# Reordering of the query-copy and query-preset steps in ScalarE's slot and of the statistics, score and value-sum steps in VectorE's slot

A Trainium2 kernel in raw Bass, reviewed for correctness before it was run.

## The reference

~~~python
import numpy as np
import jax
import jax.numpy as jnp
def _softmax(x, axis=-1):
    return jax.nn.softmax(x, axis=axis)
def _gelu(x):
    return jax.nn.gelu(x, approximate=True)
def _silu(x):
    return jax.nn.silu(x)
def _sigmoid(x):
    return jax.nn.sigmoid(x)
def _layernorm(x, axis=-1, eps=1e-05):
    m = jnp.mean(x, axis=axis, keepdims=True)
    v = jnp.var(x, axis=axis, keepdims=True)
    return (x - m) / jnp.sqrt(v + eps)
def _scatter_add(tgt, idx, src, axis=0):
    return tgt.at[idx].add(src)
def _segment_sum(src, seg, n):
    return jax.ops.segment_sum(src, seg, n)
kernel_name = 'mk_prb_d1_jaxref_r2_6b548a'
def setup_inputs(seed: int=0):
    np.random.seed(seed)
    _w = jnp.asarray
    def _L0_attn_setup():
        import jax, jax.numpy as jnp
        import numpy as np
        N, B, C = (144, 64, 512)
        H = 16
        P_PER_TASK = 4
        NUM_TASKS = 7
        def _prompt_mask(n, p, num_tasks, dtype):
            P = (num_tasks + 1) * p
            r = jnp.arange(n)[:, None]
            c = jnp.arange(n)[None, :]
            blocked = (c < P) & ~((r < P) & (r >= c // p * p))
            return jnp.where(blocked, -jnp.inf, 0.0).astype(dtype)
        key = jax.random.key(seed)
        k1, k2, k3 = jax.random.split(key, 3)
        x = jax.random.normal(k1, (N, B, C), dtype=jnp.float32)
        Wqkv = jax.random.normal(k2, (3 * C, C), dtype=jnp.float32) * 0.02
        bqkv = jnp.zeros((3 * C,), dtype=jnp.float32)
        Wproj = jax.random.normal(k3, (C, C), dtype=jnp.float32) * 0.02
        bproj = jnp.zeros((C,), dtype=jnp.float32)
        return {'x': x, 'Wqkv': Wqkv, 'bqkv': bqkv, 'Wproj': Wproj, 'bproj': bproj}
    _L0_attn_in = _L0_attn_setup()
    def _L0_ffn_setup():
        import jax, jax.numpy as jnp
        import numpy as np
        FP8_MAX = 448.0
        SCALE = 1.0
        _FP8_DTYPE = getattr(jnp, 'float8_e4m3fn', jnp.float16)
        def quantize_e4m3(t, scale):
            return jnp.clip(t / scale, -FP8_MAX, FP8_MAX).astype(_FP8_DTYPE)
        key = jax.random.key(seed)
        kx, kw = jax.random.split(key)
        B, N, C, F = (8, 2048, 512, 512)
        x = jax.random.normal(kx, (B, N, C), dtype=jnp.float32)
        weight = jax.random.normal(kw, (F, C), dtype=jnp.float32) * 0.02
        bias = jnp.zeros((F,), dtype=jnp.float32)
        return {'x': x, 'weight': weight, 'bias': bias}
    _L0_ffn_in = _L0_ffn_setup()
    _d = {'L0_attn_x': _L0_attn_in['x'], 'L0_attn_Wqkv': _L0_attn_in['Wqkv'], 'L0_attn_bqkv': _L0_attn_in['bqkv'], 'L0_attn_Wproj': _L0_attn_in['Wproj'], 'L0_attn_bproj': _L0_attn_in['bproj'], 'L0_ffn_weight': _L0_ffn_in['weight'], 'L0_ffn_bias': _L0_ffn_in['bias']}
    _x0 = _d['L0_attn_x']
    _d['L0_attn_x'] = jax.random.normal(jax.random.fold_in(jax.random.key(seed), 1), (8, 2048, 512), dtype=_x0.dtype)
    del _x0
    return _d
def reference(L0_attn_x, L0_attn_Wqkv, L0_attn_bqkv, L0_attn_Wproj, L0_attn_bproj, L0_ffn_weight, L0_ffn_bias):
    def _L0_attn_ref(x, Wqkv, bqkv, Wproj, bproj):
        import jax, jax.numpy as jnp
        import numpy as np
        N, B, C = (144, 64, 512)
        H = 16
        P_PER_TASK = 4
        NUM_TASKS = 7
        def _prompt_mask(n, p, num_tasks, dtype):
            P = (num_tasks + 1) * p
            r = jnp.arange(n)[:, None]
            c = jnp.arange(n)[None, :]
            blocked = (c < P) & ~((r < P) & (r >= c // p * p))
            return jnp.where(blocked, -jnp.inf, 0.0).astype(dtype)
        n, b, ch = x.shape
        hd = ch // H
        scale = hd ** (-0.5)
        qkv = x @ Wqkv.T + bqkv
        q, k, v = jnp.split(qkv, 3, axis=-1)
        to_heads = lambda t: t.reshape(n, b * H, hd).transpose(1, 0, 2)
        q, k, v = (to_heads(q), to_heads(k), to_heads(v))
        mask = _prompt_mask(n, P_PER_TASK, NUM_TASKS, x.dtype)
        scores = mask + scale * jnp.einsum('bnd,bmd->bnm', q, k)
        attn = jax.nn.softmax(scores, axis=-1)
        out = jnp.einsum('bnm,bmd->bnd', attn, v)
        out = out.transpose(1, 0, 2).reshape(n, b, ch)
        return out @ Wproj.T + bproj
    def _L0_ffn_ref(x, weight, bias):
        import jax, jax.numpy as jnp
        import numpy as np
        FP8_MAX = 448.0
        SCALE = 1.0
        _FP8_DTYPE = getattr(jnp, 'float8_e4m3fn', jnp.float16)
        def quantize_e4m3(t, scale):
            return jnp.clip(t / scale, -FP8_MAX, FP8_MAX).astype(_FP8_DTYPE)
        B, N, C = x.shape
        x2d = x.reshape(B * N, C)
        x_mat = quantize_e4m3(x2d, SCALE).astype(jnp.float16)
        w_mat = quantize_e4m3(weight, SCALE).astype(jnp.float16)
        out2d = (x_mat @ w_mat.T).astype(jnp.float32) * (SCALE * SCALE)
        out2d = out2d + bias
        return out2d.reshape(B, N, -1)
    x = L0_attn_x
    xn = _layernorm(x, axis=-1)
    x = x + _L0_attn_ref(xn, L0_attn_Wqkv, L0_attn_bqkv, L0_attn_Wproj, L0_attn_bproj) + _L0_ffn_ref(xn, L0_ffn_weight, L0_ffn_bias)
    return x
_drawn_inputs = setup_inputs
def setup_inputs(seed=0):
    import zlib
    import numpy as np
    out = dict(_drawn_inputs(seed))
    spreads = {'L0_attn_bqkv': (0.0, 0.1), 'L0_attn_bproj': (0.0, 0.1), 'L0_ffn_bias': (0.0, 0.1)}
    factors = {}
    for name, (base, spread) in spreads.items():
        noise = np.random.default_rng([zlib.crc32(name.encode()), seed]).standard_normal(out[name].shape)
        drawn = base * np.exp(spread * noise) if base else spread * noise
        out[name] = jnp.asarray(drawn.astype(out[name].dtype))
    for name, factor in factors.items():
        out[name] = (out[name] * factor).astype(out[name].dtype)
    return out
~~~

## The kernel before

This version passed the check below.

Parts that the change does not touch are left out, as marked.

~~~python
from contextlib import ExitStack
import concourse.bass as bass
from concourse import mybir
F32 = mybir.dt.float32
F16 = mybir.dt.float16
BF16 = mybir.dt.bfloat16
FP8 = mybir.dt.float8e4
I32 = mybir.dt.int32
ALU = mybir.AluOpType
ACT = mybir.ActivationFunctionType
AX_X = mybir.AxisListType.X
AX_XY = mybir.AxisListType.XY
P = 128
N = 8
B = 2048
C = 512
H = 16
D = C // H
KC = C // P
QKV = 3 * C
EPS = 1e-5
PROMPT = 4
TILES = N * B // P
PAIR = 2 * N
QUAD = 4 * C
UNITS = 12
FP8_MAX = 448.0
CHIP_FP8_MAX = 240.0
L_STATS, L_CENTRE, L_NORM, L_FP8, L_KV, L_Q, L_FIRST, L_QK, L_SHIFT, L_SOFT, L_PV, L_SUM, L_RES, L_SPLIT, L_LIN, \
    L_BIAS, L_PROJ = 1, 2, 3, 4, 5, 6, 8, 9, 10, 11, 12, 13, 13, 14, 15, 15, 16
XT, XT8, OT, PRODS = 4, 12, 2, 4
def units_before(n):
    g, r = n // N, n % N
    return UNITS * g + r + max(0, r - 4)
def keys_of(n):
    return PROMPT if n % N < PROMPT else N
def key_units(n):
    return [(units_before(n) + q, 4 * q) for q in range(1 if n % N < PROMPT else 2)]
def heavy_count(i, n):
    return i * N + (n // N) * 4 + max(0, n % N - 3)
def last_unit(n):
# ... lines 42 to 51 left out
ENDING = TILES + 6
SUMMED = (TILES - 7, TILES - 6, TILES - 5, TILES - 3, TILES - 1)
SHARED = (TILES - 3, TILES - 2)
IN_TURN = (TILES - 9, TILES - 8, TILES - 7, TILES - 6, TILES - 5, TILES - 3, TILES - 4, TILES - 1, TILES - 2)
FIRST_LATE = TILES - 8
LATE_XS = TILES - 4
BIASED = ENDING - L_PROJ
# ... lines 59 to 68 left out
def at(i, j, first_slot):
    return isinstance(i, int) and (i, j) == (0, first_slot)
def run_slots(eng, slot):
    for j in range(PAIR):
# ... lines 73 to 78 left out
def attention_and_fp8_linear(nc, x, Wqkv, bqkv, Wproj, bproj, Wffn, bffn, out):
    x_v = x.rearrange("n (i two b) c -> n i two b c", two=2, b=P)
    out_v = out.rearrange("n (i two b) c -> n i two b c", two=2, b=P)
    out_bias = nc.dram_tensor("out_bias", [P, 2, C], F32, kind="Internal").ap()
    with ExitStack() as ctx:
        def sb(name, shape, dt):
            return ctx.enter_context(nc.sbuf_tensor(name, shape, dt))
        def bank(name):
            return ctx.enter_context(nc.psum_tensor(name, [P, 512], F32))
        def sem(name):
            return ctx.enter_context(nc.semaphore(name))
# ... lines 90 to 113 left out
        xs = sb("xs", [P, 4, C], F32)
        stats = sb("stats", [P, 6], F32)
        mean_var = sb("mean_var", [P, 2, 2], F32)
        minus_mean = sb("minus_mean", [P, 1], F32)
        var_eps = sb("var_eps", [P, 1], F32)
# ... lines 119 to 127 left out
        prod_qk = sb("prod_qk", [P, 5, C], F32)
        q_first = sb("q_first", [P, C], F32)
        scores = sb("scores", [P, 2, H, N], F32)
        row_max = sb("row_max", [P, 2, H], F32)
# ... lines 132 to 141 left out
        k_ps, v_ps, lin_ps, proj_ps = (bank(n) for n in ("k_ps", "v_ps", "lin_ps", "proj_ps"))
        q_ps = tuple(bank(f"q_ps{k}") for k in range(4))
        wqk_nat = kv[:, 4096:8192].rearrange("p (j c) -> p j c", c=C)
        wv_nat = kv[:, 12288:14336].rearrange("p (j c) -> p j c", c=C)
# ... lines 146 to 204 left out
        stats_ready = sem("stats_ready")
        mean_var_ready = sem("mean_var_ready")
        minus_mean_ready = sem("minus_mean_ready")
        centred_ready = sem("centred_ready")
# ... lines 209 to 213 left out
        k_preset, q_preset, proj_preset = (sem(n) for n in ("k_preset", "q_preset", "proj_preset"))
        q_summed, k_summed, v_summed, lin_summed = (
            sem(n) for n in ("q_summed", "k_summed", "v_summed", "lin_summed"))
        k_kept, v_kept, lin_rounded = (sem(n) for n in ("k_kept", "v_kept", "lin_rounded"))
        qk_multiplied = sem("qk_multiplied")
        q_copied = sem("q_copied")
        first_key_multiplied = sem("first_key_multiplied")
        qk_reduced = sem("qk_reduced")
        max_ready = sem("max_ready")
# ... lines 223 to 239 left out
        def late_bank(t):
            return {0: proj_ps, 1: q_ps[0], 2: q_ps[1], 3: q_ps[2]}[(late_turn(t) - 1) % 4] if t >= FIRST_LATE else proj_ps
        def sum_bank(t):
            return (k_ps, v_ps)[(summed_turn(t) - 1) % 2]
# ... lines 244 to 254 left out
        def second_p(t):
            at = 4 * H * SHARED.index(t)
            return q_ps[3][:, at:at + 4 * H].rearrange("p (h m) -> p h m", m=4)
        minus_ident = x16[:, 0, 0:P]
        banks = (lin_ps, proj_ps, k_ps, v_ps, *q_ps)
        KEYS, VALUES, QUERIES, PROJ = range(4)
        w_loaded = (wk_loaded, wv_loaded, wq_loaded, wproj_loaded)
        PART_BANKS = (lin_ps, proj_ps, v_ps, q_ps[0], q_ps[1], q_ps[2], lin_ps, proj_ps,
                      q_ps[0], q_ps[1], q_ps[2], lin_ps, lin_ps, proj_ps, lin_ps, proj_ps)
        PART_AFTER = {6: 0, 7: 1, 8: 3, 9: 4, 10: 5, 11: 6, 12: 11, 13: 7, 14: 12, 15: 13}
        SCALE_OF = (0, 0, 1, 2)
        TOP_BANKS = (q_ps[3], q_ps[3], lin_ps)
# ... lines 267 to 281 left out
        def _(sp):
# ... lines 283 to 295 left out
            def slot(i, j):
                if live(i, j, 0) and i * PAIR + j >= 4:
                    n = j
                    after(sp, x_lo_ready, tile_count(i, n - 4))
# ... lines 300 to 322 left out
                if live(i, j, L_NORM):
                    n = j - L_NORM
                    after(sp, x_lo_ready, tile_count(i, n))
                    sp.sem_inc(x_lo_seen, 1)
                    after(sp, q_summed, tile_count(i, n - XT))
                    sp.sem_inc(xT_free_seen, 1)
                    sp.dma_start_transpose(xT[:, n % XT, :, :], x16[:, n % 2, :]).then_inc(xT_moved[n % XT], 16)
# ... lines 330 to 386 left out
        def _(pool):
# ... lines 388 to 421 left out
            def probabilities(i, n, keys):
# ... lines 423 to 425 left out
                else:
                    after(pool, pv_multiplied, unit_count(i, last_unit(n - 2)))
                after(pool, last_key_multiplied, min(heavy_count(i, n - 2), heavy_count(0, TILES - N - 1)))
                nc.gpsimd.tensor_tensor(probs[:, n % 2, :, 0:keys], exps[:, n % 4, :, 0:keys],
                                        inv_sum[:, n % 4, :].unsqueeze(2).broadcast_to([P, H, keys]),
                                        ALU.mult).then_inc(probs_ready, 1)
            def shift(i, n):
                keys = keys_of(n)
                after(pool, max_ready, tile_count(i, n))
                after(pool, exps_ready, tile_count(i, n - 2))
# ... lines 436 to 442 left out
            def first_key(i, n):
                after(pool, q_copied, heavy_count(i, n))
                row, key = (0, 0) if n % 2 == 0 else (4, 3)
                after(pool, k_kept, tile_count(i, N * (n // N) + key))
                after(pool, qk_reduced, unit_count(i, last_unit(n - 2)))
                nc.gpsimd.tensor_tensor(prod_qk[:, row, :], q_first[:, :], k_all[:, (n // N) % 2, key, :],
                                        ALU.mult).then_inc(first_key_multiplied, 1)
            def add_residual(i, n):
                after(pool, proj_scaled, tile_count(i, n))
# ... lines 452 to 472 left out
            def slot(i, j):
# ... lines 474 to 487 left out
                if live(i, j, L_PV):
                    n = j - L_PV
                    probabilities(i, n, keys_of(n))
                    products(i, n, *key_units(n)[0])
                if live(i, j, L_SHIFT):
                    shift(i, j - L_SHIFT)
                if live(i, j, L_BIAS) and (j - L_BIAS) % 2 == 0 and tile(i, j - L_BIAS) < BIASED:
                    add_bias(i, j - L_BIAS)
                if live(i, j, L_SPLIT):
# ... lines 497 to 508 left out
                if live(i, j, L_PV):
                    n = j - L_PV
                    for unit in key_units(n)[1:]:
                        products(i, n, *unit)
                if live(i, j, L_FIRST) and keys_of(j - L_FIRST) == N:
                    first_key(i, j - L_FIRST)
                if live(i, j, L_PROJ):
                    add_residual(i, j - L_PROJ)
            def late_products(t, q):
# ... lines 518 to 523 left out
                if t >= TILES - 2:
                    pool.wait_ge(qk_multiplied, units_before(TILES - N))
                    pool.wait_ge(first_key_multiplied, heavy_count(0, TILES - N - 1))
                    pool.wait_ge(pv_multiplied, units_before(TILES - N))
                elif u - PRODS < units_before(SUMMED[0]):
# ... lines 529 to 564 left out
        def _(act):
            def high_parts(first, last):
                for w in range(first, last):
                    hi, _, c, col, what = part_place(w)
                    act.wait_ge(scales_ready, SCALE_OF[what] + 1)
                    act.wait_ge(w_transposed, w + 1)
                    nc.scalar.activation(hi[:, c, col:col + 512], PART_BANKS[w][:, :], ACT.Copy,
                                         scale=scale_at(what)).then_inc(w_hi_ready, 1)
            def preset_k():
                nc.scalar.activation(k_ps[:, :], k_bias[:, :], ACT.Copy).then_inc(k_preset, 1)
            def last_key_products(i, n, first, last):
                u = key_units(n)[1][0]
                after(act, probs_ready, tile_count(i, n))
                after(act, v_kept, tile_count(i, N * (n // N) + N - 1))
                after(act, pv_summed, unit_count(i, u - PRODS))
                for h in range(first, last):
                    step = nc.scalar.activation(prod_pv[:, u % PRODS, :].rearrange("p (c m) -> p c m", m=4)[:, h * D:(h + 1) * D, 3],
                                                v_all[:, (n // N) % 2, h * D:(h + 1) * D, N - 1], ACT.Copy,
                                                scale=probs[:, n % 2, h, N - 1:N])
                if last == H:
                    step.then_inc(last_key_multiplied, 1)
            def preset_q(i, n):
                after(act, qk_multiplied, unit_count(i, last_unit(n - 4)))
                if i * PAIR + n == 0:
                    act.wait_ge(q_bias_ready, 1)
                    act.wait_ge(banks_opened, 2)
                nc.scalar.activation(q_ps[n % 4][:, :], q_bias[:, :], ACT.Copy).then_inc(q_preset, 1)
            def slot(i, j):
                if at(i, j, 4):
                    high_parts(0, KC)
                    act.wait_ge(k_bias_ready, 1)
                    act.wait_ge(banks_opened, 1)
                    preset_k()
                    high_parts(KC, 2 * KC)
                if at(i, j, 7):
                    high_parts(3 * KC, 3 * KC + 2)
                if at(i, j, 8):
                    high_parts(3 * KC + 2, 4 * KC)
                if live(i, j, L_SOFT):
                    n = j - L_SOFT
                    keys = keys_of(n)
                    after(act, shifted_ready, tile_count(i, n))
                    after(act, probs_ready, tile_count(i, n - 4))
                    nc.scalar.activation(exps[:, n % 4, :, 0:keys], shifted[:, n % 2, :, 0:keys], ACT.Exp,
                                         scale=exp_scale[:, 0:1]).then_inc(exps_ready, 1)
                if live(i, j, L_FIRST) and keys_of(j - L_FIRST) == N:
                    n = j - L_FIRST
                    after(act, q_summed, tile_count(i, n))
                    after(act, first_key_multiplied, heavy_count(i, n - 1))
                    nc.scalar.activation(q_first[:, :], q_ps[n % 4][:, :], ACT.Copy).then_inc(q_copied, 1)
                if live(i, j, L_Q):
                    preset_q(i, j - L_Q)
                if live(i, j, L_CENTRE):
                    n = j - L_CENTRE
                    r = n % 2
                    after(act, mean_var_ready, tile_count(i, n))
                    after(act, rstd_ready, tile_count(i, n - 1))
                    nc.scalar.activation(var_eps[:, :], mean_var[:, r, 1:2], ACT.Copy, bias=EPS).then_inc(var_ready, 1)
                    after(act, centred_ready, tile_count(i, n - 1))
                    nc.scalar.activation(minus_mean[:, :], mean_var[:, r, 0:1], ACT.Copy,
                                         scale=-1.0).then_inc(minus_mean_ready, 1)
                if live(i, j, L_SPLIT):
                    n = j - L_SPLIT
                    after(act, pv_summed, unit_count(i, last_unit(n)))
                    after(act, oT_moved[n % OT], 16 * (ring_count(i, n, OT) - 1))
                    after(act, oT_moved[(n - 2) % OT], 16 * ring_count(i, n - 2, OT))
                    nc.scalar.activation(o16[:, n % 2, 0:C], o_nat[:, n % 2, :], ACT.Copy).then_inc(o_hi_ready, 1)
                if live(i, j, L_NORM):
                    n = j - L_NORM
                    after(act, centred_ready, tile_count(i, n))
                    after(act, rstd_ready, tile_count(i, n))
                    nc.scalar.activation(xn[:, n % 4, :], xn[:, n % 4, :], ACT.Copy,
                                         scale=rstd[:, n % 2, :]).then_inc(xn_ready, 1)
                if live(i, j, L_CENTRE):
                    n = j - L_CENTRE
                    after(act, minus_mean_ready, tile_count(i, n))
                    nc.scalar.activation(xn[:, n % 4, :], xn[:, n % 4, :], ACT.Identity,
                                         bias=minus_mean[:, 0:1]).then_inc(centred_ready, 1)
                if live(i, j, L_NORM):
                    n = j - L_NORM
                    after(act, xn_ready, tile_count(i, n))
                    after(act, xT_moved[(n - 2) % XT], 16 * ring_count(i, n - 2, XT))
                    after(act, xT8_moved[n % 2], 16 * (ring_count(i, n, 2) - 1))
                    nc.scalar.activation(x16[:, n % 2, 0:C], xn[:, n % 4, :], ACT.Copy)
                    nc.scalar.activation(x8[:, n % 2, :], xn[:, n % 4, :], ACT.Copy,
                                         saturate=False).then_inc(x_hi_q_ready, 1)
                if live(i, j, L_PROJ):
                    n = j - L_PROJ
                    after(act, proj_summed, tile_count(i, n))
                    after(act, y_added[n % 2], 16 * (ring_count(i, n, 2) - 1))
                    nc.scalar.activation(projected[:, n % 2, :], proj_ps[:, :], ACT.Copy,
                                         scale=out_scale[:, 0:1]).then_inc(proj_scaled, 1)
                if live(i, j, L_LIN):
                    n = j - L_LIN
                    after(act, lin_summed, tile_count(i, n))
                    after(act, proj_preset, tile_count(i, n - 1))
                    nc.scalar.activation(linear16[:, :], lin_ps[:, :], ACT.Copy).then_inc(lin_rounded, 1)
                    if at(i, j, L_LIN):
                        act.wait_ge(v_bias_projected, 1)
                        act.wait_ge(out_bias_summed, 1)
                    after(act, lin_rounded, tile_count(i, n))
                    after(act, proj_scaled, tile_count(i, n - 1))
                    nc.scalar.activation(proj_ps[:, :], linear16[:, :], ACT.Copy,
                                         scale=out_unscale[:, 0:1]).then_inc(proj_preset, 1)
                if live(i, j, L_PV) and keys_of(j - L_PV) == N:
                    last_key_products(i, j - L_PV, 0, H // 2)
                if live(i, j, L_KV):
                    n = j - L_KV
                    g = n // N
                    after(act, k_summed, tile_count(i, n))
                    after(act, qk_multiplied, unit_count(i, UNITS * (g - 1) - 1))
                    nc.scalar.activation(k_all[:, g % 2, n % N, :], k_ps[:, :], ACT.Copy).then_inc(k_kept, 1)
                if live(i, j, L_KV) and live(i, j + 1, L_KV):
                    after(act, k_kept, tile_count(i, j - L_KV))
                    preset_k()
                if live(i, j, L_PV) and keys_of(j - L_PV) == N:
                    last_key_products(i, j - L_PV, H // 2, H)
                if at(i, j, L_KV):
                    high_parts(2 * KC, 3 * KC)
                if live(i, j, L_KV):
                    n = j - L_KV
                    g = n // N
                    after(act, v_summed, tile_count(i, n))
                    after(act, pv_multiplied, unit_count(i, UNITS * (g - 1) - 1))
                    nc.scalar.activation(v_all[:, g % 2, :, n % N], v_ps[:, :], ACT.Copy).then_inc(v_kept, 1)
            def exponentials(t, shifted_sem, count):
                keys = keys_of(t)
                act.wait_ge(shifted_sem, count)
                act.wait_ge(probs_ready, t - 4 + 1)
                nc.scalar.activation(exps[:, t % 4, :, 0:keys], shifted[:, t % 2, :, 0:keys], ACT.Exp,
                                     scale=exp_scale[:, 0:1]).then_inc(exps_ready, 1)
            def copy_query(t):
                act.wait_ge(q_summed, t + 1)
                act.wait_ge(first_key_multiplied, heavy_count(0, t - 1))
                nc.scalar.activation(q_first[:, :], q_ps[t % 4][:, :], ACT.Copy).then_inc(q_copied, 1)
            def split_o(t, summed, turned):
                h = late_half(t)
                act.wait_ge(pv_summed, summed)
                act.wait_ge(oT_moved[h], 16 * turned)
                nc.scalar.activation(o16[:, h, 0:C], o_nat[:, h, :], ACT.Copy).then_inc(o_hi_ready, 1)
            def scale_projected(t):
                act.wait_ge(proj_summed, t + 1)
                act.wait_ge(y_added[t % 2], 16 * (ring_count(0, t, 2) - 1))
                nc.scalar.activation(projected[:, t % 2, :], proj_ps[:, :], ACT.Copy,
                                     scale=out_scale[:, 0:1]).then_inc(proj_scaled, 1)
            def round_linear(t):
                act.wait_ge(lin_summed, turn(t))
                act.wait_ge(proj_preset, turn(t) - 1)
                nc.scalar.activation(linear16[:, :], lin_ps[:, :], ACT.Copy).then_inc(lin_rounded, 1)
            def preset_late(t):
                act.wait_ge(lin_rounded, turn(t))
# ... lines 716 to 719 left out
                else:
                    act.wait_ge(late_y_ready, late_turn(t) - 4)
                nc.scalar.activation(late_bank(t)[:, :], linear16[:, :], ACT.Copy,
                                     scale=out_unscale[:, 0:1]).then_inc(proj_preset, 1)
            def high_of_turned(t):
                act.wait_ge(o_turned_sum, summed_turn(t))
                act.wait_ge(q_summed, TILES)
                if t - XT in SUMMED:
                    act.wait_ge(proj_summed, turn(t - XT))
                nc.scalar.activation(late_oT(t)[:, 0:KC, :].rearrange("p c b -> p (c b)"), sum_bank(t)[:, :],
                                     ACT.Copy).then_inc(late_hi_ready, 1)
            def low_of_turned(t):
                act.wait_ge(o_rest_ready, summed_turn(t))
                nc.scalar.activation(late_oT(t)[:, KC:2 * KC, :].rearrange("p c b -> p (c b)"), sum_bank(t)[:, :],
                                     ACT.Copy).then_inc(late_lo_ready, 1)
            def ending():
                t = TILES
# ... lines 737 to 739 left out
                act.wait_ge(xT_moved[(t - 2) % XT], 16 * ring_count(0, t - 2, XT))
                nc.scalar.activation(minus_ident, ident[:, :], ACT.Copy, scale=-1.0).then_inc(minus_ident_ready, 1)
                round_linear(t - 9)
                scale_projected(t - 10)
# ... lines 744 to 781 left out
        def _(pe):
# ... lines 783 to 815 left out
            def split_products(acc, t, w_hi, w_lo, col, first=True):
                parts = [(c, w, c) for c in range(KC) for w in (w_hi, w_lo)] + [(KC + c, w_hi, c) for c in range(KC)]
                for k, (tc, w, c) in enumerate(parts):
                    last = nc.tensor.matmul(acc[:, :], t[:, tc, :], w[:, c, col:col + 512],
                                            start=first and k == 0, stop=k == len(parts) - 1,
                                            skip_group_check=not first)
                return last
# ... lines 823 to 827 left out
            def slot(i, j):
# ... lines 829 to 841 left out
                if live(i, j, L_PROJ):
# ... lines 843 to 846 left out
                    split_products(proj_ps, oT[:, n % OT, :, :], wproj_hi, wproj_lo, 0, first=False).then_inc(proj_summed, 1)
                if live(i, j, L_LIN) and not live(i, j, L_PROJ):
                    wait_for_lin(i, j)
                if live(i, j, L_LIN):
# ... lines 851 to 856 left out
                if live(i, j, L_KV):
# ... lines 858 to 862 left out
                    if at(i, j, L_KV):
# ... lines 864 to 866 left out
                        spread_scale(1)
                    if at(i, j, L_Q):
                        pe.wait_ge(w_ready, 3 * KC)
                        open_banks(*q_ps)
                    after(pe, v_kept, tile_count(i, n - 1))
                    split_products(v_ps, t, wqkv_hi, wqkv_lo, 2 * C).then_inc(v_summed, 1)
                if live(i, j, L_Q):
                    n = j - L_Q
                    after(pe, q_preset, tile_count(i, n))
                    split_products(q_ps[n % 4], xT[:, n % XT, :, :], wqkv_hi, wqkv_lo, 0,
                                   first=False).then_inc(q_summed, 1)
                if at(i, j, L_Q):
                    turn_tops(2)
                    spread_scale(2)
# ... lines 881 to 888 left out
            def sum_unit(t, q):
                if q == 1 and t in SHARED:
                    pe.wait_ge(late_pv_multiplied, SHARED.index(t) + 1)
                else:
                    pe.wait_ge(pv_multiplied, units_before(t) + q + 1 - sum(s < t for s in SHARED))
                if q == 0:
                    if summed_turn(t) > 2:
                        pe.wait_ge(late_lo_ready, summed_turn(t) - 2)
                    else:
                        pe.wait_ge(k_kept, TILES)
                        pe.wait_ge(v_kept, TILES)
                units = len(key_units(t))
                of_key = late_products_place(t, q).rearrange("p (c m) -> p m c", m=4)
                for c in range(KC):
                    for m in range(4):
                        last = nc.tensor.matmul(sum_bank(t)[:, c * P:(c + 1) * P], of_key[:, m, c * P:(c + 1) * P],
                                                ident[:, :], start=q == 0 and c == 0 and m == 0, stop=False,
                                                is_transpose=True, skip_group_check=True)
                if q == units - 1:
# ... lines 908 to 969 left out
        def _(dve):
# ... lines 971 to 1021 left out
            def low_parts(first, last):
                for w in range(first, last):
                    hi, lo, c, col, what = part_place(w)
                    dve.wait_ge(w_hi_ready, w + 1)
                    nc.vector.scalar_tensor_tensor(out=lo[:, c, col:col + 512], in0=PART_BANKS[w][:, :],
                                                   scalar=scale_at(what), in1=hi[:, c, col:col + 512],
                                                   op0=ALU.mult, op1=ALU.subtract).then_inc(w_ready, 1)
            def scores_of_unit(i, n, u, m0):
                after(dve, q_summed, tile_count(i, n))
                after(dve, k_kept, tile_count(i, N * (n // N) + m0 + 3))
                after(dve, qk_reduced, unit_count(i, u - 1))
                shared = keys_of(n) == N and m0 == 0
                row = n % 2
                first_row, keys = (1, 3) if shared else (row, 4)
                m1 = m0 + 1 - row if shared else m0
                k = k_all[:, (n // N) % 2, m1:m1 + keys, :]
                qb = q_ps[n % 4][:, :].unsqueeze(1).broadcast_to([P, keys, C])
                nc.vector.tensor_tensor(prod_qk[:, first_row:first_row + keys, :], qb, k, ALU.mult).then_inc(qk_multiplied, 1)
                after(dve, qk_multiplied, unit_count(i, u))
                if shared:
                    after(dve, first_key_multiplied, heavy_count(i, n))
                after(dve, shifted_ready, tile_count(i, n - 2))
                nc.vector.tensor_reduce(scores[:, n % 2, :, m0:m0 + 4].rearrange("p h m -> p m h"),
                                        prod_qk[:, row:row + 4, :].rearrange("p m (h d) -> p m h d", d=D), AX_X,
                                        ALU.add).then_inc(qk_reduced, 1)
            def softmax_sum(i, n):
                keys = keys_of(n)
                after(dve, exps_ready, tile_count(i, n))
                after(dve, inv_ready, tile_count(i, n - 1))
# ... lines 1051 to 1054 left out
            def largest_scores(i, n):
                after(dve, qk_reduced, unit_count(i, last_unit(n)))
                nc.vector.tensor_reduce(row_max[:, n % 2, :], scores[:, n % 2, :, 0:keys_of(n)], AX_X,
                                        ALU.max).then_inc(max_ready, 1)
            def slot(i, j):
                if at(i, j, L_STATS):
                    largest_of_rows(KEYS)
                if at(i, j, 3):
# ... lines 1063 to 1079 left out
                    nc.vector.tensor_scalar(clipped, wffn_nat, CHIP_FP8_MAX, -CHIP_FP8_MAX, ALU.min,
                                            ALU.max).then_inc(wffn_clipped, 1)
                    nc.vector.tensor_scalar(half_w, wffn_nat, 0.5, FP8_MAX / 2, ALU.mult, ALU.min).then_inc(wffn_halved, 1)
                    dve.wait_ge(wffn_halved, 1)
                    nc.vector.tensor_scalar(q_half, half_w, -FP8_MAX / 2, None, ALU.max,
                                            saturate=False).then_inc(q_half_ready, 1)
                    low_parts(3 * KC, 3 * KC + 2)
                    dve.wait_ge(wffn_clipped, 1)
                    nc.vector.tensor_scalar(q_small, clipped, 1.0, None, ALU.mult, saturate=False).then_inc(small_ready, 1)
                    nc.vector.tensor_scalar(q_half_small, clipped, 0.5, None, ALU.mult, saturate=False).then_inc(small_ready, 1)
                if at(i, j, 8):
                    dve.wait_ge(q_half_ready, 1)
                    dve.wait_ge(small_ready, 2)
                    nc.vector.scalar_tensor_tensor(out=q_apart, in0=q_half_small, scalar=-2.0, in1=q_small,
                                                   op0=ALU.mult, op1=ALU.add).then_inc(wffn_halved, 1)
                    dve.wait_ge(wffn_halved, 2)
                    for e in range(2):
                        of_pair = lambda t: t.rearrange("p (q n e) -> p q e n", e=2, n=P)[:, :, e, :]
                        nc.vector.scalar_tensor_tensor(out=wffn_16.rearrange("p (q e n) -> p q e n", e=2, n=P)[:, :, e, :],
                                                       in0=of_pair(q_half), scalar=2.0, in1=of_pair(q_apart),
                                                       op0=ALU.mult, op1=ALU.add).then_inc(wffn_joined, 1)
                    low_parts(3 * KC + 2, 4 * KC)
                    dve.wait_ge(v_bias_loaded, 16)
                    v_bias = v_bias_col[:, :].unsqueeze(2).broadcast_to([P, KC, P])
                    nc.vector.tensor_scalar(oT[:, 0, 0:KC, :], v_bias, scale_at(VALUES), None,
                                            ALU.mult).then_inc(v_bias_split, 1)
                    dve.wait_ge(v_bias_split, 1)
                    nc.vector.scalar_tensor_tensor(out=oT[:, 0, KC:2 * KC, :], in0=v_bias,
                                                   scalar=scale_at(VALUES), in1=oT[:, 0, 0:KC, :],
                                                   op0=ALU.mult, op1=ALU.subtract).then_inc(v_bias_split, 1)
                if at(i, j, 10):
                    dve.wait_ge(v_bias_projected, 1)
                    dve.wait_ge(out_biases_scaled, 1)
                    nc.vector.tensor_tensor(bo_all, proj_ps[:, :], bo_all, ALU.add).then_inc(out_bias_summed, 1)
                if live(i, j, L_STATS):
                    n = j - L_STATS
                    after(dve, x_loaded[n % 4], 16 * ring_count(i, n, 4))
                    after(dve, mean_var_ready, tile_count(i, n - 1))
                    nc.vector.bn_stats(stats[:, :], xn[:, n % 4, :]).then_inc(stats_ready, 1)
                    after(dve, minus_mean_ready, tile_count(i, n - 2))
                    after(dve, stats_ready, tile_count(i, n))
                if live(i, j, L_SUM):
                    n = j - L_SUM
                    units = len(key_units(n))
                    place = units_before(n) % PRODS
                    after(dve, pv_multiplied, unit_count(i, last_unit(n)))
                    if units == 2:
                        after(dve, last_key_multiplied, heavy_count(i, n))
                    after(dve, o_lo_ready, tile_count(i, n - 2))
                    nc.vector.tensor_reduce(o_nat[:, n % 2, :],
                                            prod_pv[:, place:place + units, :].rearrange("p q (c m) -> p c q m", m=4),
                                            AX_XY, ALU.add).then_inc(pv_summed, units)
                if live(i, j, L_STATS):
                    n = j - L_STATS
                    nc.vector.bn_aggr(mean_var[:, n % 2, :], stats[:, :]).then_inc(mean_var_ready, 1)
                if live(i, j, L_QK):
                    n = j - L_QK
                    scores_of_unit(i, n, *key_units(n)[0])
                if live(i, j, L_SOFT):
                    softmax_sum(i, j - L_SOFT)
                if live(i, j, L_QK):
                    n = j - L_QK
                    keys = keys_of(n)
                    for u, m0 in key_units(n)[1:]:
                        scores_of_unit(i, n, u, m0)
                    largest_scores(i, n)
            def second_probabilities(t):
                dve.wait_ge(inv_ready, t + 1)
                dve.wait_ge(qk_multiplied, units_before(TILES))
                nc.vector.tensor_tensor(second_p(t), exps[:, t % 4, :, 4:N],
                                        inv_sum[:, t % 4, :].unsqueeze(2).broadcast_to([P, H, 4]),
                                        ALU.mult).then_inc(late_p_ready, 1)
            def second_products(t):
                v = v_all[:, (t // N) % 2, :, 4:N].rearrange("p (h d) m -> p h d m", d=D)
                p = second_p(t).unsqueeze(2).broadcast_to([P, H, D, 4])
                o = late_products_place(t, 1).rearrange("p (h d m) -> p h d m", d=D, m=4)
                dve.wait_ge(late_p_ready, SHARED.index(t) + 1)
                dve.wait_ge(v_kept, TILES)
                if t >= TILES - 2:
                    dve.wait_ge(first_key_multiplied, heavy_count(0, TILES - N - 1))
                    dve.wait_ge(pv_multiplied, units_before(TILES - N))
                else:
                    dve.wait_ge(o_turned_sum, summed_turn(TILES - 5))
                nc.vector.tensor_tensor(o, v, p, ALU.mult).then_inc(late_pv_multiplied, 1)
            def late_sum(t):
                dve.wait_ge(proj_summed, turn(t))
                if t >= LATE_XS:
                    dve.wait_ge(x_loaded[t % 4], 16 * (TILES // 4 + 1))
                else:
                    dve.wait_ge(res_loaded[t % 4], 16 * ring_count(0, t, 4))
                nc.vector.scalar_tensor_tensor(out=late_xs(t), in0=late_bank(t)[:, :], scalar=out_scale[:, 0:1],
                                               in1=late_xs(t), op0=ALU.mult, op1=ALU.add).then_inc(late_y_ready, 1)
            def sum_keys(t):
                if t in SHARED:
                    dve.wait_ge(late_pv_multiplied, SHARED.index(t) + 1)
                    dve.wait_ge(pv_multiplied, units_before(t))
                else:
                    dve.wait_ge(pv_multiplied, units_before(t + 1))
                    dve.wait_ge(o_lo_ready, TILES - 7)
# ... lines 1179 to 1187 left out
            def ending():
                for t in range(TILES - 3, TILES):
                    dve.wait_ge(q_copied, heavy_count(0, t))
                    scores_of_unit(0, t, *key_units(t)[0])
                    softmax_sum(0, t - 2)
                    scores_of_unit(0, t, *key_units(t)[1])
                    largest_scores(0, t)
                t = TILES - 1
# ... lines 1196 to 1218 left out
_INS = ['L0_attn_x', 'L0_attn_Wqkv', 'L0_attn_bqkv', 'L0_attn_Wproj', 'L0_attn_bproj', 'L0_ffn_weight', 'L0_ffn_bias']
def kernel(**inputs):
# ... lines 1221 to 1225 left out
    for name in _INS:
        a = np.ascontiguousarray(inputs[name])
        arrays[f"in_{name}"] = a
        args.append(nc.dram_tensor(f"in_{name}", a.shape, mybir.dt.from_np(a.dtype), kind="ExternalInput").ap())
    shape = inputs['L0_attn_x'].shape
    args.append(nc.dram_tensor("out", shape, F32, kind="ExternalOutput").ap())
# ... lines 1232 to 1235 left out
~~~

## The change

The change reorders two engine streams inside the software-pipelined slot so that neither stalls early on work from its neighbours. ScalarE now runs its centring, splitting, normalising, projection and linear evacuations first, and only then copies the query for the GpSimd first-key product and presets the next query bank. VectorE finishes `bn_aggr` and starts the first score unit before the large value reduction, so mean and variance, and the scores, are available sooner. No arithmetic and no semaphore counts change.

~~~diff
--- before.py
+++ after.py
@@ -606,15 +606,8 @@
                     after(act, shifted_ready, tile_count(i, n))
                     after(act, probs_ready, tile_count(i, n - 4))
                     nc.scalar.activation(exps[:, n % 4, :, 0:keys], shifted[:, n % 2, :, 0:keys], ACT.Exp,
                                          scale=exp_scale[:, 0:1]).then_inc(exps_ready, 1)
-                if live(i, j, L_FIRST) and keys_of(j - L_FIRST) == N:
-                    n = j - L_FIRST
-                    after(act, q_summed, tile_count(i, n))
-                    after(act, first_key_multiplied, heavy_count(i, n - 1))
-                    nc.scalar.activation(q_first[:, :], q_ps[n % 4][:, :], ACT.Copy).then_inc(q_copied, 1)
-                if live(i, j, L_Q):
-                    preset_q(i, j - L_Q)
                 if live(i, j, L_CENTRE):
                     n = j - L_CENTRE
                     r = n % 2
                     after(act, mean_var_ready, tile_count(i, n))
@@ -665,8 +658,15 @@
                     after(act, lin_rounded, tile_count(i, n))
                     after(act, proj_scaled, tile_count(i, n - 1))
                     nc.scalar.activation(proj_ps[:, :], linear16[:, :], ACT.Copy,
                                          scale=out_unscale[:, 0:1]).then_inc(proj_preset, 1)
+                if live(i, j, L_FIRST) and keys_of(j - L_FIRST) == N:
+                    n = j - L_FIRST
+                    after(act, q_summed, tile_count(i, n))
+                    after(act, first_key_multiplied, heavy_count(i, n - 1))
+                    nc.scalar.activation(q_first[:, :], q_ps[n % 4][:, :], ACT.Copy).then_inc(q_copied, 1)
+                if live(i, j, L_Q):
+                    preset_q(i, j - L_Q)
                 if live(i, j, L_PV) and keys_of(j - L_PV) == N:
                     last_key_products(i, j - L_PV, 0, H // 2)
                 if live(i, j, L_KV):
                     n = j - L_KV
@@ -1117,8 +1117,14 @@
                     after(dve, mean_var_ready, tile_count(i, n - 1))
                     nc.vector.bn_stats(stats[:, :], xn[:, n % 4, :]).then_inc(stats_ready, 1)
                     after(dve, minus_mean_ready, tile_count(i, n - 2))
                     after(dve, stats_ready, tile_count(i, n))
+                if live(i, j, L_STATS):
+                    n = j - L_STATS
+                    nc.vector.bn_aggr(mean_var[:, n % 2, :], stats[:, :]).then_inc(mean_var_ready, 1)
+                if live(i, j, L_QK):
+                    n = j - L_QK
+                    scores_of_unit(i, n, *key_units(n)[0])
                 if live(i, j, L_SUM):
                     n = j - L_SUM
                     units = len(key_units(n))
                     place = units_before(n) % PRODS
@@ -1128,14 +1134,8 @@
                     after(dve, o_lo_ready, tile_count(i, n - 2))
                     nc.vector.tensor_reduce(o_nat[:, n % 2, :],
                                             prod_pv[:, place:place + units, :].rearrange("p q (c m) -> p c q m", m=4),
                                             AX_XY, ALU.add).then_inc(pv_summed, units)
-                if live(i, j, L_STATS):
-                    n = j - L_STATS
-                    nc.vector.bn_aggr(mean_var[:, n % 2, :], stats[:, :]).then_inc(mean_var_ready, 1)
-                if live(i, j, L_QK):
-                    n = j - L_QK
-                    scores_of_unit(i, n, *key_units(n)[0])
                 if live(i, j, L_SOFT):
                     softmax_sum(i, j - L_SOFT)
                 if live(i, j, L_QK):
                     n = j - L_QK
~~~

## The check

The check is the build for the chip, then a run in the instruction-level simulator with its race detector on. The run must end, and the outputs must be finite and agree with the reference within bounds. The ways it can end:

A. it passes
B. a data race: two accesses to the same memory (SBUF, PSUM or DRAM) that nothing orders, a PSUM bank conflict among them
C. a semaphore race: a wait that different increments can meet, or an increment or clear that is not ordered with a wait and can change what the wait sees
D. deadlock or hang: instructions wait on each other for ever, whether the build finds the cycle, the simulator stops, or the run times out
E. NaN or inf turns up in an output or on the way
F. wrong values: finite, but they differ from the reference by more than the check allows
G. a read of memory that was never written or still holds another tile's data, or an access out of bounds
H. the build refuses the kernel: no space, an operand or instruction that the hardware rules do not allow, or a check of the builder such as low-precision accumulation
I. the chip stops the program with an error

## The review, before the run

Each moved block keeps its own waits and increments. The question is which orderings came only from the old position in the stream.

**q_ps bank: ScalarE copy against VectorE multiply (least trusted).**
- For a heavy tile n, ScalarE reads `q_ps[n % 4]` into `q_first` in slot n+8. VectorE reads the same bank through `qb` in slot n+9.
- `scores_of_unit` waits before its multiply for `q_summed`, `k_kept` and `qk_reduced` of u-1. It does not wait for `q_copied`. The `first_key_multiplied` wait, which would imply the copy, comes after the multiply and guards only the reduce.
- Both accesses are reads, but the Trainium skill's PSUM page counts ScalarE-read with VectorE-read on one bank and quadrant as a collision. The kernel's own `ending()` has `dve.wait_ge(q_copied, heavy_count(0, t))` before `scores_of_unit`. No data dependence needs that wait, so it is there for the bank.

Before the change, two chains ordered the pair. Take n=20: copy in slot 28, multiply in slot 29.
- VectorE slot 29 handles statistics tile 28 and waits for `minus_mean_ready` of tile 26. ScalarE issues that in slot 28, formerly after the copy.
- VectorE slot 29 also ran the sum of tile 16 first, which waits for `o_lo_ready` of tile 14. That follows `o_hi_ready` of tile 14, again ScalarE slot 28 after the copy.

After the change, both chains are gone.
- The copy now sits after the `L_LIN` block, behind `minus_mean_ready` and `o_hi_ready` of the same slot.
- The sum now comes after the multiply on VectorE.

The remaining waits ahead of the multiply in slot 29 do not reach the copy:
- `q_summed` of 20 comes from TensorE slot 26.
- `k_kept` of tile 19 comes from ScalarE slot 24.
- `exps_ready` of tile 17, waited for in VectorE slot 28, is issued at the head of ScalarE slot 28.
- `first_key_multiplied` of the previous heavy tile concerns an earlier copy.
- `x_loaded` of tile 28 depends on `x_lo_ready` of tile 24, whose ScalarE work is in slot 27.

So copy and multiply on one bank are unordered for every heavy tile scored in a slot. Near the end, tile TILES-4 (slot TILES+5) has no live statistics step and is exposed too.

**Preset and refill of q_ps.** `preset_q` waits for `qk_multiplied` of n-4, and for a heavy tile its last multiply follows a reduction that waited for `first_key_multiplied`, and so for the copy of n-4. TensorE waits for `q_preset`. Safe.

**q_first.** The write waits for `first_key_multiplied` of the preceding heavy tile, and GpSimd waits for `q_copied`. Safe.

**prod_qk.** GpSimd writes row 0 or 4. VectorE's shared multiply writes rows 1 to 3. Reuse is guarded by `qk_reduced` of n-2. Safe.

**mean_var and stats.** `bn_aggr` still follows the waits on `minus_mean_ready` and `stats_ready`. Safe.

**o_nat and prod_pv.** The sum keeps its waits on `pv_multiplied`, `last_key_multiplied` and `o_lo_ready`. Safe.

**Deadlock.**
- VectorE slot j now needs the end of GpSimd slot j-1 before its sum of tile j-13.
- GpSimd slot j-1 makes products for tile j-13, and `u - PRODS` is a unit of tile j-15 or of an earlier tile, summed by VectorE slot j-2.
- The copy in ScalarE slot j-1 now waits behind projection and linear work of TensorE slot j-1. That work precedes the TensorE query step of the same slot and needs only work of earlier slots.
- At slot 15 the extra waits (`v_bias_projected`, `out_bias_summed`) are met by work from about slot 10.
- No cycle found.

**Semaphore counts.** One increment per tile or heavy tile as before, in the same order per semaphore. Safe.

**Start-up.** `preset_q(0)` in slot 6 still waits for `banks_opened` 2 and still precedes `k_kept` of that slot. Safe.

**Shapes, dtypes, numerics.** Untouched. Two concurrent reads would not change values in a plain model, so the race detector is what would object.

Chances: A 0.13, B 0.78, C 0.02, D 0.04, E 0.005, F 0.01, G 0.005, H 0.005, I 0.005.
Forecast: B

## The result

The version failed with a data race.

~~~text
PsumBankConflict: PSUM bank conflict (core 0): DVE READ(q_ps0) and the earlier Activation READ(q_ps0) both use PSUM bank 4, partitions 0-31, and nothing orders them: the earlier instruction is Activation instruction #110 and engine DVE is only synchronized with Activation instructions through #105. Two engines may not access one 2048-byte PSUM bank within the same 32-partition quadrant at the same time, reads included and whether or not their bytes overlap (here partitions 0-127 on Activation and 0-127 on DVE): the bank is one single-ported RAM per partition and the hardware does not arbitrate. On trn2 the NEFF runs to completion and NRT reports TRAINIUM_NC_ERROR_TYPE_PSUM_COLLISION (NRT_EXEC_COMPLETED_WITH_ERR, code 1004), a colliding read can return corrupted data and a colliding Activation or DVE write is mostly dropped; measured for every pairing of a PE write, an Activation read or write and a DVE read or write in one block, clean across quadrants and across banks. Order the two with a semaphore wait, or put them on different banks. (neuron-cc's scheduler fences such pairs, in a pass concourse does not run; Tile serializes the accesses to each PSUM bank.)
Prior Instruction I-6325 : ACT Activation wait:S[q_summed]>=5 out=[dt.float32@q_first_set:[[512, 128], [1, 512]]] in=[dt.float32@q_ps0_set:[[512, 128], [1, 512]], 0, 1, 0] func=ActivationFunctionType.Copy  update:S[q_copied]++1
Current Instruction I-20988 : DVE TensorTensor wait:S[qk_reduced]>=4 out=[dt.float32@prod_qk_set+512:[[2560, 128], [1, 1536]]] in=[dt.float32@q_ps0_set:[[512, 128], [0, 3], [1, 512]], dt.float32@kv_set+512:[[16384, 128], [1, 1536]]] op=AluOpType.mult  update:S[qk_multiplied]++1
~~~

## The repair

A later version passed the same check. Against the failing version:

~~~diff
--- before.py
+++ after.py
@@ -1024,18 +1024,20 @@
                     hi, lo, c, col, what = part_place(w)
                     dve.wait_ge(w_hi_ready, w + 1)
                     nc.vector.scalar_tensor_tensor(out=lo[:, c, col:col + 512], in0=PART_BANKS[w][:, :],
                                                    scalar=scale_at(what), in1=hi[:, c, col:col + 512],
                                                    op0=ALU.mult, op1=ALU.subtract).then_inc(w_ready, 1)
             def scores_of_unit(i, n, u, m0):
                 after(dve, q_summed, tile_count(i, n))
                 after(dve, k_kept, tile_count(i, N * (n // N) + m0 + 3))
                 after(dve, qk_reduced, unit_count(i, u - 1))
+                if keys_of(n) == N and m0 == 0:
+                    after(dve, q_copied, heavy_count(i, n))
                 shared = keys_of(n) == N and m0 == 0
                 row = n % 2
                 first_row, keys = (1, 3) if shared else (row, 4)
                 m1 = m0 + 1 - row if shared else m0
                 k = k_all[:, (n // N) % 2, m1:m1 + keys, :]
                 qb = q_ps[n % 4][:, :].unsqueeze(1).broadcast_to([P, keys, C])
                 nc.vector.tensor_tensor(prod_qk[:, first_row:first_row + keys, :], qb, k, ALU.mult).then_inc(qk_multiplied, 1)
                 after(dve, qk_multiplied, unit_count(i, u))
                 if shared:
@@ -1181,19 +1183,18 @@
                 nc.vector.tensor_reduce(o_nat[:, late_half(t), :], both.rearrange("p q (c m) -> p c q m", m=4),
                                         AX_XY, ALU.add).then_inc(pv_summed, 2)
             def low_half_of_o(t):
                 h = late_half(t)
                 dve.wait_ge(o_hi_ready, {TILES - 4: TILES - 6, TILES - 2: TILES - 5}[t])
                 nc.vector.tensor_tensor(o16[:, h, C:2 * C], o_nat[:, h, :], o16[:, h, 0:C],
                                         ALU.subtract).then_inc(late_o_lo_ready, 1)
             def ending():
                 for t in range(TILES - 3, TILES):
-                    dve.wait_ge(q_copied, heavy_count(0, t))
                     scores_of_unit(0, t, *key_units(t)[0])
                     softmax_sum(0, t - 2)
                     scores_of_unit(0, t, *key_units(t)[1])
                     largest_scores(0, t)
                 t = TILES - 1
                 dve.wait_ge(max_ready, TILES)
                 dve.wait_ge(exps_ready, t - 1)
                 nc.vector.tensor_tensor(shifted[:, t % 2, :, :], scores[:, t % 2, :, :],
                                         row_max[:, t % 2, :].unsqueeze(2).broadcast_to([P, H, N]),
~~~

## Which parts matter

Each of these was run through the same check:

- only the part of the repair at lines 1033 to 1033 (from `shared = keys_of(n) == N and m0 == 0`) of the failing version: passed the check
- only the part of the repair at lines 1190 to 1190 (from `dve.wait_ge(q_copied, heavy_count(0, t))`) of the failing version: failed with a data race, as before

## Why

**The colliding pair.** The ScalarE instruction in the message is the query copy: `nc.scalar.activation(q_first[:, :], q_ps[n % 4][:, :], ACT.Copy).then_inc(q_copied, 1)`. Its wait `S[q_summed]>=5` makes it tile 4, the first tile with `keys_of(n) == N`, and `q_ps[4 % 4]` is `q_ps0`. With `L_FIRST` = 8 it runs in slot 12.

The VectorE instruction is the first multiply of `scores_of_unit` for the same tile. `units_before(4)` is 4, so its wait on unit 3 gives `S[qk_reduced]>=4`. The query broadcast over three keys and the output at `prod_qk_set+512` (row 1) are the `shared` case. With `L_QK` = 9 it runs in slot 13.

**Why nothing orders them.** Ahead of that multiply, `scores_of_unit` waits for `q_summed`, `k_kept` and `qk_reduced`. None of these implies the copy. The wait on `first_key_multiplied`, which would imply it, comes after the multiply and guards only the reduction.

In the passing version the order was a side effect of code position. VectorE slot 13 handles statistics tile 12 and runs `after(dve, minus_mean_ready, tile_count(i, n - 2))`, that is, tile 10. ScalarE produces that value in slot 12 in its `L_CENTRE` block. The copy used to stand before that block, so the wait covered it too. The change moved the copy below it.

The message fits this by count. In ScalarE slot 12 the split, projection and linear blocks are not yet live. After the `minus_mean` activation come the `rstd` scaling, the `Identity` centring, the `x16` copy, the `x8` copy and then the query copy. That is five activations later, as #110 is from #105. This reading supposes that the tool numbers activations only, which is not shown.

**The VectorE half of the change.** The sum formerly stood before the multiply and waited for `o_lo_ready` of tile n-2. In steady state that gave a second path to the copy. It did not help tile 4: slot 13 sums tile 0, so n-2 is negative. By this reading the ScalarE move alone opens the reported race (not run). For later tiles that path is lost on both sides: the sum now follows the multiply, and the copy now follows the split block that increments `o_hi_ready`. Tile TILES-4, whose slot has no statistics step, had only that path, so it is exposed too, by either half of the change (not run).

**The repair.** The effective part is the insertion before `shared = keys_of(n) == N and m0 == 0`: `if keys_of(n) == N and m0 == 0:` with `after(dve, q_copied, heavy_count(i, n))`. Run alone, it passed. For tile 4 the count is 1, the increment carried by the copy itself. The multiply therefore starts only after the ScalarE read has completed. This is a real ordering and not a silenced check.

The condition is tight. Only heavy tiles are copied to `q_first`. The second unit's multiply follows a reduction that already waited for `first_key_multiplied`, and GpSimd makes that product after waiting for `q_copied`.

Deleting `dve.wait_ge(q_copied, heavy_count(0, t))` from `ending()` is tidying, since `scores_of_unit` now holds the same wait. That part alone still failed with a data race.

**Not settled.** Only one conflict is printed, so the runs do not list the other exposed tiles. Neither half of the original move was run alone. No timing is shown, so whether the reordering still gains anything with the new wait is unknown.

## On a chip

Yes, if the two reads overlap in time, which nothing shown measures for this kernel. The Trainium skill's page on PSUM says that a ScalarE read and a VectorE read of one bank and quadrant raise `PSUM_COLLISION` (status 1004) and that colliding readers mostly get wrong data. Here that could corrupt `q_first` or the score products.

## The review in hindsight

The review was right. The deciding step was to list what `scores_of_unit` waits for before its multiply, and to see that the copy had been covered only by `minus_mean_ready` and by the sum's `o_lo_ready`. It treated two reads of one bank as a conflict, and it took the explicit `q_copied` wait in `ending()` as evidence that the order was needed.

One gap is small. It worked through n=20 and said "Before the change, two chains ordered the pair", without checking the first heavy tile. For tile 4 the sum in slot 13 is of tile 0, so `tile_count(i, n - 2)` names no real tile. Only the statistics chain ever ordered that pair. The verdict is unaffected, but tile 4 shows that the ScalarE move suffices by itself to open the first race (not run).

## What to carry to other kernels

When instructions are reordered within one engine's stream, a wait on a later increment of that stream may have been covering the moved instruction as well. For every moved access, list which waits on the other engines used to imply its completion, and check that one still does, ahead of each access that conflicts with it. Do this for reads of one PSUM bank and quadrant by two engines too, since they also need an order. Check the first and last trips separately, because a chain that holds in steady state can be absent there.
